# Two-stage computation of the weight scaling units in the prologue, with the QKV weight handled first

A Trainium2 kernel in raw Bass, reviewed for correctness before it was run.

## The reference

~~~python
import numpy as np
import jax
import jax.numpy as jnp
def _softmax(x, axis=-1):
    return jax.nn.softmax(x, axis=axis)
def _gelu(x):
    return jax.nn.gelu(x, approximate=True)
def _silu(x):
    return jax.nn.silu(x)
def _sigmoid(x):
    return jax.nn.sigmoid(x)
def _layernorm(x, axis=-1, eps=1e-05):
    m = jnp.mean(x, axis=axis, keepdims=True)
    v = jnp.var(x, axis=axis, keepdims=True)
    return (x - m) / jnp.sqrt(v + eps)
def _scatter_add(tgt, idx, src, axis=0):
    return tgt.at[idx].add(src)
def _segment_sum(src, seg, n):
    return jax.ops.segment_sum(src, seg, n)
kernel_name = 'mk_conv_preact_d2_conv_nhwc512_r2_5e03ec'
def setup_inputs(seed: int=0):
    np.random.seed(seed)
    _w = jnp.asarray
    def _rec_inputs():
        import jax
        import jax.numpy as jnp
        _gk = jax.random.key(seed)
        x = -0.0003929 + 0.9999 * jax.random.normal(jax.random.fold_in(_gk, 1), (8, 32, 32, 256), jnp.float32)
        return x
    x = _rec_inputs()
    def _L0_conv_setup():
        import jax, jax.numpy as jnp
        import numpy as np
        DIM = 256
        NUM_HEADS = 8
        B, NW, W = (8, 32, 32)
        key = jax.random.key(seed)
        k1, k2, k3 = jax.random.split(key, 3)
        x = jax.random.normal(k1, (B, NW, W, DIM), dtype=jnp.float32)
        w_qkv = jax.random.normal(k2, (DIM, 3 * DIM), dtype=jnp.float32) * DIM ** (-0.5)
        w_proj = jax.random.normal(k3, (DIM, DIM), dtype=jnp.float32) * DIM ** (-0.5)
        b_proj = jnp.zeros((DIM,), dtype=jnp.float32)
        return {'x': x, 'w_qkv': w_qkv, 'w_proj': w_proj, 'b_proj': b_proj}
    _L0_conv_all = _L0_conv_setup()
    _L0_conv_in = {k: v for k, v in _L0_conv_all.items() if k in ('w_qkv', 'w_proj', 'b_proj')}
    del _L0_conv_all
    def _L1_conv_setup():
        import jax, jax.numpy as jnp
        import numpy as np
        key = jax.random.key(seed)
        k1, k2, k3, k4, k5 = jax.random.split(key, 5)
        B, H, W, C = (4, 32, 32, 256)
        ratio = 8
        d = C // ratio
        x = jax.random.normal(k1, (B, H, W, C), dtype=jnp.float32)
        Wq = jax.random.normal(k2, (C, d), dtype=jnp.float32) * np.sqrt(2.0 / C)
        Wk = jax.random.normal(k3, (C, d), dtype=jnp.float32) * np.sqrt(2.0 / C)
        Wv = jax.random.normal(k4, (C, C), dtype=jnp.float32) * np.sqrt(2.0 / C)
        gamma = jax.random.normal(k5, (1,), dtype=jnp.float32)
        return {'x': x, 'Wq': Wq, 'Wk': Wk, 'Wv': Wv, 'gamma': gamma}
    _L1_conv_all = _L1_conv_setup()
    _L1_conv_in = {k: v for k, v in _L1_conv_all.items() if k in ('Wq', 'Wk', 'Wv', 'gamma')}
    del _L1_conv_all
    return {'x': x, 'L0_conv_w_qkv': _L0_conv_in['w_qkv'], 'L0_conv_w_proj': _L0_conv_in['w_proj'], 'L0_conv_b_proj': _L0_conv_in['b_proj'], 'L1_conv_Wq': _L1_conv_in['Wq'], 'L1_conv_Wk': _L1_conv_in['Wk'], 'L1_conv_Wv': _L1_conv_in['Wv'], 'L1_conv_gamma': _L1_conv_in['gamma']}
def reference(x, L0_conv_w_qkv, L0_conv_w_proj, L0_conv_b_proj, L1_conv_Wq, L1_conv_Wk, L1_conv_Wv, L1_conv_gamma):
    import jax
    import jax.numpy as jnp
    def _L0_conv_ref(x, w_qkv, w_proj, b_proj):
        import jax, jax.numpy as jnp
        import numpy as np
        DIM = 256
        NUM_HEADS = 8
        B, NW, W = (8, 32, 32)
        batch, nw, w, dim = x.shape
        heads = NUM_HEADS
        dh = dim // heads
        scale = dh ** (-0.5)
        qkv = jnp.einsum('bnwc,cd->bnwd', x, w_qkv)
        qkv = qkv.reshape(batch, nw, w, 3, heads, dh)
        qkv = jnp.transpose(qkv, (3, 0, 4, 1, 2, 5))
        q, k, v = (qkv[0], qkv[1], qkv[2])
        attn = jnp.einsum('bhnqd,bhnkd->bhnqk', q, k) * scale
        attn = jax.nn.softmax(attn, axis=-1)
        out = jnp.einsum('bhnqk,bhnkd->bhnqd', attn, v)
        out = out.reshape(batch, nw, w, dim)
        return jnp.einsum('bnwc,cd->bnwd', out, w_proj) + b_proj
    def _L1_conv_ref(x, Wq, Wk, Wv, gamma):
        import jax, jax.numpy as jnp
        import numpy as np
        B, H, W, C = x.shape
        N = H * W
        q = jnp.einsum('bhwc,cd->bhwd', x, Wq).reshape(B, N, -1)
        k = jnp.einsum('bhwc,cd->bhwd', x, Wk).reshape(B, N, -1)
        v = jnp.einsum('bhwc,cd->bhwd', x, Wv).reshape(B, N, C)
        energy = jnp.einsum('bid,bjd->bij', k, q)
        attn = jax.nn.softmax(energy, axis=-1)
        out = jnp.einsum('bij,bjc->bic', attn, v)
        out = out.reshape(B, H, W, C)
        return gamma * out
    def _gn(v, G=32, eps=1e-05):
        B_, H_, W_, C_ = v.shape
        g = v.reshape(B_, H_, W_, G, C_ // G)
        m = jnp.mean(g, axis=(1, 2, 4), keepdims=True)
        s = jnp.var(g, axis=(1, 2, 4), keepdims=True)
        return ((g - m) / jnp.sqrt(s + eps)).reshape(v.shape)
    def _ln_c(v, eps=1e-06):
        m = jnp.mean(v, axis=-1, keepdims=True)
        s = jnp.var(v, axis=-1, keepdims=True)
        return (v - m) / jnp.sqrt(s + eps)
    def _ln_t(v, eps=1e-05):
        m = jnp.mean(v, axis=-1, keepdims=True)
        s = jnp.var(v, axis=-1, keepdims=True)
        return (v - m) / jnp.sqrt(s + eps)
    def _to_tokens(v):
        B_, H_, W_, C_ = v.shape
        return v.reshape(B_, H_ * W_, C_)
    def _from_tokens(t, like):
        return t.reshape(like.shape)
    x = x + _L0_conv_ref(_gn(x), L0_conv_w_qkv, L0_conv_w_proj, L0_conv_b_proj)
    x = x + _L1_conv_ref(_gn(x), L1_conv_Wq, L1_conv_Wk, L1_conv_Wv, L1_conv_gamma)
    return x
_drawn_inputs = setup_inputs
def setup_inputs(seed=0):
    import zlib
    import numpy as np
    out = dict(_drawn_inputs(seed))
    spreads = {'L0_conv_b_proj': (0.0, 0.1)}
    factors = {}
    for name, (base, spread) in spreads.items():
        noise = np.random.default_rng([zlib.crc32(name.encode()), seed]).standard_normal(out[name].shape)
        drawn = base * np.exp(spread * noise) if base else spread * noise
        out[name] = jnp.asarray(drawn.astype(out[name].dtype))
    for name, factor in factors.items():
        out[name] = (out[name] * factor).astype(out[name].dtype)
    return out
~~~

## The kernel before

This version passed the check below.

Parts that the change does not touch are left out, as marked.

~~~python
import concourse.bass as bass
from concourse import mybir
from contextlib import ExitStack
F32 = mybir.dt.float32
F16 = mybir.dt.float16
ALU = mybir.AluOpType
ACT = mybir.ActivationFunctionType
X = mybir.AxisListType.X
P = 128
IMAGES, TOKENS, CH = 8, 1024, 256
TILES = TOKENS // P
CT = CH // P
CHUNK = 512
CHUNKS = TOKENS // CHUNK
TPC = CHUNK // P
HEADS, DH = 8, 32
WIN = 32
GROUP = 8
DVE_HIGH = (1, 3, 4)
VCOL = CH + 2
EPS = 1e-5
ROW_SCALE = 2.0 ** 15
def nth(b, per, n):
    return b * per + n
def build(nc, x, w_qkv, w_proj, b_proj, wq1, wk1, wv1, gamma, ident_d, group_d, masks_d, out):
    x_v = x.rearrange("b (t y) w c -> b t (y w) c", t=TILES)
    out_v = out.rearrange("b (t y) w c -> b t (y w) c", t=TILES)
    with ExitStack() as ctx:
        def sb(name, shape, dt=F32):
            return ctx.enter_context(nc.sbuf_tensor(name, shape, dt))
        def sem(name):
            return ctx.enter_context(nc.semaphore(name))
# ... lines 33 to 95 left out
        pa = ctx.enter_context(nc.psum_tensor("pa", [P, 4, CHUNK], F32))
        pb = ctx.enter_context(nc.psum_tensor("pb", [P, 4, CHUNK], F32))
# ... lines 98 to 228 left out
        def value_bank(b, j):
            return pb[:, 2 + j % 2, :]
        def qk_bank(b, c):
            return pb[:, 2 + c, :] if last_image(b) else pb[:, c, :]
        def energy_T_banks(b, jt):
            return pb[:, 2:4, :] if last_image(b) and jt % 2 == 1 else pb[:, 0:2, :]
        def split3(out_ap, lhs, rhs, start=True, stop=True):
            (lh, ll), (rh, rl) = lhs, rhs
            nc.tensor.matmul(out_ap, lh, rh, start=start, stop=False)
            nc.tensor.matmul(out_ap, lh, rl, start=False, stop=False)
            return nc.tensor.matmul(out_ap, ll, rh, start=False, stop=stop)
        def last_image(b):
            return isinstance(b, int) and b == IMAGES - 1
        def next_to_last(b):
            return isinstance(b, int) and b == IMAGES - 2
        def result_bank(b, it):
            if last_image(b):
                return pa[:, it, :] if it < 4 else pb[:, it - 4, :]
            if next_to_last(b) and not 4 <= it < 6:
                return pa[:, it if it < 4 else it - 4, :]
            return pb[:, 2 + it % 2, :]
        def out_banks(g):
            return pa[:, 2 * g:2 * g + 2, :].rearrange("p a (n i us) -> p (a n) us i", i=4, us=8)
# ... lines 252 to 258 left out
        def k_spread(eng, b, c):
# ... lines 260 to 262 left out
            eng.nop(nofuse=True)
            cols = slice(c * CHUNK, (c + 1) * CHUNK)
            for r in range(4):
                rows = slice(32 * r, 32 * r + 32)
                eng.dma_start(diag[rows, :, r, cols], qkT[rows, 2:4, cols]).then_inc(a_kd[c], 16)
        def p_spread(eng, b, c, ws=range(4)):
            eng.wait_ge(a_pt, nth(b, 2, c + 1))
# ... lines 270 to 272 left out
            for w in ws:
                rows = slice(32 * w, 32 * w + 32)
                eng.dma_start(diag[rows, c, w, :], pT[rows, c, :]).then_inc(a_pd[c], 16)
        def a_regroup_part(eng, landed, u, ns):
            eng.wait_ge(a_ol, nth(0, 2, 2))
            eng.nop(nofuse=True)
            for n in ns:
                r, s = 2 * u + n // 4, n % 4
                eng.dma_start(o_dst[32 * s:32 * s + 32, r], o_src[32 * r:32 * r + 32, :, s]).then_inc(landed[u], 16)
        def a_regroup(eng, landed, b, rs):
            eng.wait_ge(a_ol, nth(b, 2, 2))
            eng.nop(nofuse=True)
            after(eng, a_y, nth(b, 4, 0))
            eng.nop(nofuse=True)
            for r in rs:
                for s in range(4):
                    eng.dma_start(o_dst[32 * s:32 * s + 32, r], o_src[32 * r:32 * r + 32, :, s]).then_inc(landed, 16)
        def b_stacks(eng, landed, b, ns=range(4)):
            eng.wait_ge(b_qkl, nth(b, 2, 2))
            eng.nop(nofuse=True)
            after(eng, b_st, nth(b, 8, 0))
            eng.nop(nofuse=True)
            for n in ns:
                to, frm = ((q_stack[0:64, :], qk_hl[0:64, :]), (k_stack[32:96, :], qk_hl[64:128, :]),
                           (q_stack[64:96, :], qk_hl[0:32, :]), (k_stack[0:32, :], qk_hl[64:96, :]))[n]
                eng.dma_start(to, frm).then_inc(landed, 16)
        block = ctx.enter_context(nc.Block())
        @block.sync
        def _(sp):
            sp.dma_start(ident[:], ident_d).then_inc(s_turn, 16)
            def load(b):
                for c in range(CHUNKS):
                    after(sp, n_["a"]["tr"], nth(b, 4, 0))
                    sp.nop(nofuse=True)
                    after(sp, a_xb, nth(b, 1, 0))
                    sp.nop(nofuse=True)
                    src = x_v[b] if isinstance(b, int) else x_v[bass.ds(b, 1)].rearrange("o t p c -> (o t) p c")
                    sp.dma_start(xin[:, c * TPC:(c + 1) * TPC, :],
                                 src[c * TPC:(c + 1) * TPC].rearrange("t p c -> p t c")).then_inc(a_load[c], 16)
            def first(i, b, o, m, f):
                if m: p_spread(sp, i + 1, 0)
                if o: store_pair(sp, i - 1, 0)
                if m: p_spread(sp, i + 1, 1)
                for j in (1, 2):
                    if o: store_pair(sp, i - 1, j)
            def second(i, b, o, m, f):
                more = f and not (isinstance(i, int) and i + 3 >= IMAGES)
                if m: a_regroup(sp, a_ox, i + 1, (0, 1) if last_image(i + 1) else range(4))
                if more and not m: load(i + 3)
                if f: k_spread(sp, i + 2, 0)
                if f: k_spread(sp, i + 2, 1)
                if more and m: load(i + 3)
                if m: b_stacks(sp, b_stack, i + 1, (0, 2) if last_image(i + 1) else range(4))
            sp.dma_start(xin[:, 0:TPC, :], x_v[0, 0:TPC].rearrange("t p c -> p t c")).then_inc(a_load[0], 16)
            for n, w in enumerate((wq1, wq1, wk1, wk1)):
                sp.dma_start(wqk1_f[:, :, n * 32:(n + 1) * 32], w.rearrange("(a p) n -> p a n", p=P)).then_inc(s_wqk1, 16)
            sp.dma_start(wp_f, w_proj.rearrange("(a p) n -> p a n", p=P)).then_inc(s_wp, 16)
            load(1)
            sp.wait_ge(s_pool, 2)
            sp.nop(nofuse=True)
            k_spread(sp, 0, 0)
            k_spread(sp, 0, 1)
            p_spread(sp, 0, 0, (0, 1))
            p_spread(sp, 0, 1, (0, 1))
            k_spread(sp, 1, 0)
            for u in range(2):
                a_regroup_part(sp, a_fx, u, (0, 3, 6))
            k_spread(sp, 1, 1)
            load(2)
            b_stacks(sp, b_stack, 0, (0, 2))
            p_spread(sp, 1, 0)
            p_spread(sp, 1, 1)
            all_steps(sp, first, second)
            for j in range(4):
                sp.wait_ge(b_out[j], nth(IMAGES, 16, 0))
        @block.tensor
        def _(pe):
            def transposes(k, b, jobs):
                u = bufs[k]
                for j in jobs:
                    c, ct = divmod(j, CT)
                    if k == "a":
                        pe.wait_ge(a_load[c], nth(b, 16, 16))
                        if image(b, 1):
                            pe.wait_ge(s_unit, 1)
                        else:
                            after(pe, a_sub, nth(b, 2, 0))
                    else:
                        pe.wait_ge(a_x1, nth(b, 4, 2 * (c + 1)))
                        if j < 2:
                            after(pe, b_vl, nth(b, 4, j - 1))
                        else:
                            pe.wait_ge(u["s_xt"], nth(b, 4, j - 1))
                    for t in range(TPC):
                        last = nc.tensor.transpose(turn_bank(k, b, j)[:, t * P:(t + 1) * P],
                                                   u["src"][:, c * TPC + t, ct * P:(ct + 1) * P], ident[:])
                    last.then_inc(u["s_tr"], 1)
            def group_mean(k, b):
                u = bufs[k]
                pe.wait_ge(u["s_mv"], nth(b, 2, 2))
                nc.tensor.matmul(group_bank(k, b, 0), group_avg[:], u["mv"][:, :, 0], start=True, stop=True).then_inc(u["s_gm"], 1)
            def group_var(k, b):
                u = bufs[k]
                pe.wait_ge(u["s_var"], nth(b, 1, 1))
                nc.tensor.matmul(group_bank(k, b, 1), group_avg[:], u["e"][:], start=True, stop=True).then_inc(u["s_gv"], 1)
            def project_T(out_ap, wh, wl, cols, c, nh, nl):
                tok = slice(c * CHUNK, (c + 1) * CHUNK)
                for ct in range(CT):
                    last = split3(out_ap, (wh[:, ct, cols], wl[:, ct, cols]), (nh[:, ct, tok], nl[:, ct, tok]),
                                  start=(ct == 0), stop=(ct == CT - 1))
                return last
            def project(out_ap, lhs, wh, wl, cols):
                for ct in range(CT):
                    last = split3(out_ap, (lhs[0][:, ct], lhs[1][:, ct]), (wh[:, ct, cols], wl[:, ct, cols]),
                                  start=(ct == 0), stop=(ct == CT - 1))
                return last
            def a_project_qk(b, c, ds):
                for d in ds:
# ... lines 391 to 399 left out
                    else:
                        pe.wait_ge(a_x1, nth(b, 4, d - 3))
                    project_T(pa[:, d, :], wqkv_h, wqkv_l, slice(d * P, (d + 1) * P), c, a_nh, a_nl).then_inc(a_qk, 1)
            def a_project_v(b, js):
                for j in js:
# ... lines 405 to 412 left out
                    for t in range(2):
                        tok = slice((2 * j + t) * P, (2 * j + t + 1) * P)
                        last = project(pb[:, j % 2, t * CH:(t + 1) * CH], (a_nh[:, :, tok], a_nl[:, :, tok]),
                                       wqkv_h, wqkv_l, slice(2 * CH, 3 * CH))
                    last.then_inc(a_v, 1)
            def a_scores(b, cs=range(CHUNKS)):
# ... lines 419 to 426 left out
                for t in range(cs[0] * TPC, (cs[-1] + 1) * TPC):
                    for g in range(2):
                        for w in range(4):
                            n = t * 4 + w
                            tok = slice(n * WIN, (n + 1) * WIN)
                            col = (2 * (t % 2) + g) * P
                            last = nc.tensor.matmul(pa[32 * w:32 * w + 32, t // 2, col:col + P].rearrange("p (r k) -> p r k", r=4),
# ... lines 434 to 482 left out
            def b_project_qk(b, b_next, c):
# ... lines 484 to 488 left out
                else:
                    after(pe, b_exp, nth(b, 8, 0))
                project_T(qk_bank(b, c), wqk1_h, wqk1_l, slice(0, P), c, b_nh, b_nl).then_inc(b_qk, 1)
            def b_project_v(b, js):
                for j in js:
# ... lines 494 to 609 left out
            def next_to_last_second(i):
# ... lines 611 to 626 left out
                outputs_behind(i, (0, 1, 2), range(4))
                group_mean("b", i + 1)
                outputs_behind(i, (3,), (0, 1))
                group_var("b", i + 1)
# ... lines 631 to 646 left out
            def second(i, b, o, m, f):
# ... lines 648 to 655 left out
                if b: b_energy_T(i, 1)
                if f: a_project_qk(i + 2, 0, (1,))
                if b and not f: b_project_v(i, (3,))
                if b: b_energy_T(i, 2)
                if f: a_project_qk(i + 2, 0, (2, 3))
                if b: b_energy_T(i, 3)
                if f: a_project_qk(i + 2, 1, (0,))
                if b: b_energy_T(i, 4)
                if b and f and not image(i, 0): b_project_v(i, (3,))
                if f: a_project_qk(i + 2, 1, (1,))
                if b: b_energy_T(i, 5)
                if m: a_projection(i + 1, f, (0, 1))
                if b: b_energy_T(i, 6)
                if m: a_projection(i + 1, f, (2,))
                if m: transposes("b", i + 1, (0, 1))
                if m: a_projection(i + 1, f, (3,))
                if b: b_energy_T(i, 7)
                if f: a_project_qk(i + 2, 1, (2,))
                if f: a_project_qk(i + 2, 1, (3,))
                if m: transposes("b", i + 1, (2, 3))
                for j in range(4):
                    if m and j == 2: group_var("b", i + 1)
                    if f: a_project_v(i + 2, (j,))
                    if m and j == 0: group_mean("b", i + 1)
                if f: a_scores(i + 2)
                for c in range(CHUNKS):
                    if m: b_project_qk(i + 1, f, c)
            pe.wait_ge(s_turn, 16)
            transposes("a", 0, range(4))
            pe.wait_ge(s_group, 16)
            group_mean("a", 0)
            group_var("a", 0)
            pe.wait_ge(s_wmax, 1)
            nc.tensor.transpose(pb[0:5, 0, 0:P], wmax[:], ident[:]).then_inc(s_wmaxT, 1)
            pe.wait_ge(s_diag, 1)
            nc.tensor.matmul(pb[:, 1, 0:5], ones5[:], wmax_diag[:], start=True, stop=True).then_inc(s_unit_ps, 1)
            transposes("a", 1, range(4))
            pe.wait_ge(s_ready, 1)
            a_project_qk(0, 0, range(4))
            a_project_qk(0, 1, (0, 1))
            group_mean("a", 1)
            a_project_qk(0, 1, (2, 3))
            a_project_v(0, (0,))
            group_var("a", 1)
            a_project_v(0, (1, 2, 3))
            a_scores(0)
            a_project_qk(1, 0, range(4))
            a_project_v(1, (0,))
            a_project_qk(1, 1, range(4))
            a_project_v(1, (1,))
            a_output(0, True, 0)
            a_output(0, True, 1)
            a_project_v(1, (2, 3))
            a_scores(1, (0,))
            pe.wait_ge(s_ready, 5)
            a_projection(0, True, range(4))
            transposes("b", 0, (0, 1))
            a_scores(1, (1,))
            transposes("b", 0, (2, 3))
            group_mean("b", 0)
            group_var("b", 0)
            pe.wait_ge(s_pool, 6)
            pe.wait_ge(s_ident, 1)
            for c in range(CHUNKS):
                b_project_qk(0, True, c)
# ... lines 721 to 723 left out
            b_project_v(0, (2,))
            group_mean("a", 2)
            b_project_v(0, (3,))
            b_energy(0, 1, True)
# ... lines 728 to 736 left out
        def _(act):
            def copy_T(k, b, jobs):
                u = bufs[k]
                for j in jobs:
# ... lines 741 to 744 left out
                    nc.scalar.activation(u["xT"][:, ct, c * CHUNK:(c + 1) * CHUNK], turn_bank(k, b, j), ACT.Copy).then_inc(u["s_xt"], 1)
            def normalise(k, b, chunks=range(CHUNKS)):
                u = bufs[k]
                act.wait_ge(u["s_nb"], nth(b, 1, 1))
# ... lines 749 to 758 left out
            def a_copy_q(b, c):
                for d in range(2):
                    act.wait_ge(a_qk, nth(b, 8, 4 * c + d + 1))
                    after(act, a_s, nth(b, 2, 0))
                    nc.scalar.activation(qkT[:, d, c * CHUNK:(c + 1) * CHUNK], pa[:, d, :], ACT.Copy, scale=f_q[:, 0:1]).then_inc(a_qe, 1)
            def a_copy_v(b, js):
                for j in js:
                    act.wait_ge(a_v, nth(b, 4, j + 1))
                    after(act, a_o, nth(b, 1, 0))
                    nc.scalar.activation(v_tok[:, 2 * j:2 * j + 2, :].rearrange("p t n -> p (t n)"), pb[:, j % 2, :], ACT.Copy).then_inc(a_ve, 1)
            def a_exponential(b, c):
                act.wait_ge(a_sub, nth(b, 2, c + 1))
# ... lines 771 to 786 left out
            def b_rows_in(b):
                act.wait_ge(b_row, nth(b, 1, 1))
                nc.scalar.activation(k_stack[96:98, :], pb[96:98, 0:2, :].rearrange("p a n -> p (a n)"), ACT.Copy).then_inc(b_rows, 1)
            def b_exponential(b, jt):
                act.wait_ge(b_st, nth(b, 8, jt + 1))
                after(act, b_el, nth(b, 8, jt - 1))
                src = energy_T_banks(b, jt).rearrange("p a n -> p (a n)")
                if jt not in DVE_HIGH:
                    nc.scalar.activation(e_h[:, jt, :], src, ACT.Exp, scale=f_energy[:, 0:1])
                nc.scalar.activation(e32[:, jt % 2, :], src, ACT.Exp, scale=f_energy[:, 0:1]).then_inc(b_exp, 1)
            def b_scaled(b, it):
                if last_image(b) and it == 7: return
# ... lines 799 to 804 left out
            def first(i, b, o, m, f):
                if m: a_exponential(i + 1, 1)
                if o: b_scaled(i - 1, 0)
                if f: copy_T("a", i + 2, range(4))
                for it in range(1, 5):
                    if o: b_scaled(i - 1, it)
                if f: normalise("a", i + 2, (0,))
                if o: b_scaled(i - 1, 5)
                if f: normalise("a", i + 2, (1,))
                if o: b_scaled(i - 1, 6)
                if m: a_out_high(i + 1)
                if o: b_scaled(i - 1, 7)
                if last_image(i): b_v_high(i, range(3))
            def second(i, b, o, m, f):
# ... lines 819 to 828 left out
                if f: a_copy_q(i + 2, 0)
                if b: b_exponential(i, 3)
                if b: b_exponential(i, 4)
                if b and f and not image(i, 0): b_v_high(i, (3,))
                if f: a_copy_q(i + 2, 1)
                if next_to_last(i):
                    copy_T("b", i + 1, range(4))
                    b_exponential(i, 5)
                    normalise("b", i + 1)
                    b_exponential(i, 6)
                    b_qk_high(i + 1)
                    b_exponential(i, 7)
                    return
                if b: b_exponential(i, 5)
                if b: b_exponential(i, 6)
                if m: copy_T("b", i + 1, (0, 1))
                if b: b_exponential(i, 7)
                if m: copy_T("b", i + 1, (2, 3))
                if f: a_copy_v(i + 2, (0, 1, 2))
                if m: normalise("b", i + 1, (0,))
                if f: a_copy_v(i + 2, (3,))
                if m: normalise("b", i + 1, (1,))
                if m: b_qk_high(i + 1)
                if f: a_exponential(i + 2, 0)
            act.dma_start(xin[:, TPC:, :], x_v[0, TPC:].rearrange("t p c -> p t c")).then_inc(a_load[1], 16)
            act.dma_start(group_avg[:], group_d).then_inc(s_group, 16)
            act.dma_start(bias[:], b_proj.rearrange("(o n) -> o n", o=1).broadcast_to([P, CH])).then_inc(s_bias, 16)
            act.dma_start(wqkv_f, w_qkv.rearrange("(a p) n -> p a n", p=P)).then_inc(s_wqkv, 16)
            act.dma_start(masks[:], masks_d).then_inc(s_const, 16)
            act.dma_start(gam[:], gamma.rearrange("(o n) -> o n", o=1).broadcast_to([P, 1])).then_inc(s_const, 16)
            act.dma_start(wv1_f, wv1.rearrange("(a p) n -> p a n", p=P)).then_inc(s_wv1, 16)
            def weights_high(ns):
                for n in ns:
                    w, h, l, u = scaled[n]
                    nc.scalar.activation(h, w, ACT.Copy, scale=unit_inv[:, u:u + 1]).then_inc(s_high, 1)
            copy_T("a", 0, range(4))
            normalise("a", 0, (0,))
            act.wait_ge(s_unit, 1)
            weights_high((0,))
            normalise("a", 0, (1,))
            a_copy_q(0, 0)
            copy_T("a", 1, range(4))
            a_copy_q(0, 1)
            a_copy_v(0, (0, 1))
            weights_high(range(1, 5))
            a_copy_v(0, (2, 3))
            normalise("a", 1, (0,))
            a_exponential(0, 0)
            normalise("a", 1, (1,))
            a_exponential(0, 1)
            a_copy_q(1, 0)
            p_spread(act, 0, 0, (2, 3))
            p_spread(act, 0, 1, (2, 3))
            a_copy_q(1, 1)
            a_out_high(0)
            a_copy_v(1, (0, 1))
            for u in range(2):
                a_regroup_part(act, a_fx, u, (1, 4, 7))
            a_copy_v(1, (2, 3))
            copy_T("b", 0, range(4))
            a_exponential(1, 0)
            normalise("b", 0)
            a_exponential(1, 1)
            b_qk_high(0)
            copy_T("a", 2, (0, 1, 2))
            b_stacks(act, b_stack, 0, (1, 3))
            copy_T("a", 2, (3,))
            b_v_high(0, range(4))
            normalise("a", 2)
            a_out_high(1)
            all_steps(act, first, second)
        @block.vector
        def _(dve):
            def stats(k, b, chunks=range(CHUNKS)):
                u = bufs[k]
                for c in chunks:
# ... lines 905 to 911 left out
                for ct in range(CT):
                    nc.vector.bn_aggr(u["mv"][:, ct, :], u["st"][:, ct].rearrange("p c s -> p (c s)")).then_inc(u["s_mv"], 1)
            def group_mean(k, b):
                u = bufs[k]
                dve.wait_ge(u["s_gm"], nth(b, 1, 1))
                nc.vector.tensor_scalar(u["gm"][:], group_bank(k, b, 0), -1.0, None, ALU.mult).then_inc(u["s_gmc"], 1)
                dve.wait_ge(u["s_gmc"], nth(b, 1, 1))
                nc.vector.tensor_tensor(u["d"][:], u["mv"][:, :, 0], u["gm"][:], ALU.add).then_inc(u["s_dev"], 1)
                dve.wait_ge(u["s_dev"], nth(b, 1, 1))
                nc.vector.tensor_tensor(u["e"][:], u["d"][:], u["d"][:], ALU.mult).then_inc(u["s_sq"], 1)
                dve.wait_ge(u["s_sq"], nth(b, 1, 1))
                nc.vector.tensor_tensor(u["e"][:], u["e"][:], u["mv"][:, :, 1], ALU.add).then_inc(u["s_var"], 1)
            def group_scale(k, b):
                u = bufs[k]
                dve.wait_ge(u["s_gv"], nth(b, 1, 1))
                nc.vector.tensor_scalar(u["ve"][:], group_bank(k, b, 1), EPS, None, ALU.add).then_inc(u["s_ve"], 1)
            def b_norm_split(b):
                for c in range(CHUNKS):
                    for ct in range(CT):
                        j = c * CT + ct
                        cols = slice(c * CHUNK, (c + 1) * CHUNK)
                        dve.wait_ge(n_["b"]["xn"], nth(b, 4, j + 1))
                        after(dve, b_v, nth(b, 4, 0))
                        nc.vector.tensor_copy(b_nh[:, ct, cols], b_xT[:, ct, cols]).then_inc(n_["b"]["nh"], 1)
                        dve.wait_ge(n_["b"]["nh"], nth(b, 4, j + 1))
                        nc.vector.tensor_tensor(b_nl[:, ct, cols], b_xT[:, ct, cols], b_nh[:, ct, cols], ALU.subtract).then_inc(n_["b"]["nl"], 1)
            def a_copy_k(b, c):
                for d in range(2, 4):
# ... lines 940 to 942 left out
            def a_row_max(b, c):
                dve.wait_ge(a_s, nth(b, 2, c + 1))
                s = pa[:, 2 * c:2 * c + 2, :].rearrange("p a (n k) -> p (a n) k", k=WIN)
                nc.vector.tensor_reduce(a_rmax[:, c, :], s, X, ALU.max).then_inc(a_max, 1)
            def a_subtract(b, c):
                s = pa[:, 2 * c:2 * c + 2, :].rearrange("p a (n k) -> p (a n) k", k=WIN)
# ... lines 949 to 956 left out
            def a_row_sum(b, c):
                dve.wait_ge(a_exp, nth(b, 2, c + 1))
                nc.vector.tensor_reduce(a_rsum[:, c, :], s32[:, c, :].rearrange("p (n k) -> p n k", k=WIN), X, ALU.add).then_inc(a_sum, 1)
                dve.wait_ge(a_sum, nth(b, 2, c + 1))
                nc.vector.reciprocal(a_rinv[:, c, :], a_rsum[:, c, :]).then_inc(a_inv, 1)
            def a_transpose(b, c):
                dve.wait_ge(a_prob, nth(b, 2, c + 1))
# ... lines 964 to 968 left out
            def a_residual(b, js):
                dve.wait_ge(a_xb, nth(b, 1, 1))
                after(dve, n_["b"]["tr"], nth(b, 4, 0))
                for j in js:
                    after(dve, b_copy, nth(b, 4, j - 3))
                    dve.wait_ge(a_y, nth(b, 4, j + 1))
                    nc.vector.scalar_tensor_tensor(x1[:, 2 * j:2 * j + 2, :].rearrange("p t n -> p (t n)"), proj_bank(b, j), f_proj[:, 0:1],
                                                   xb[:, 2 * j:2 * j + 2, :].rearrange("p t n -> p (t n)"), ALU.mult, ALU.add).then_inc(a_x1, 1)
            def b_qk_low(b, cs=range(CHUNKS)):
                after(dve, b_stack, nth(b, 64, 0))
                for c in cs:
                    dve.wait_ge(b_qkh, nth(b, 2, c + 1))
                    cols = slice(c * CHUNK, (c + 1) * CHUNK)
                    nc.vector.scalar_tensor_tensor(qk_hl[:, cols], qk_h[:, cols], masks[:, 0:1], qk_bank(b, c),
                                                   ALU.mult, ALU.add).then_inc(b_qkl, 1)
            def b_v_low(b, js):
                for j in js:
# ... lines 986 to 988 left out
            def b_maximum(b, it):
                dve.wait_ge(b_s, nth(b, 8, it + 1))
                nc.vector.tensor_reduce(max_neg[:, it:it + 1], energy_banks(b, it).rearrange("p a n -> p (a n)"),
                                        X, ALU.max, negate=True).then_inc(b_max, 1)
            def b_max_split(b):
                dve.wait_ge(b_max, nth(b, 8, 8))
                nc.vector.tensor_scalar(max_hl[:, :, 0], max_neg[:], 1.0 / ROW_SCALE, None, ALU.mult).then_inc(b_mxh, 1)
                dve.wait_ge(b_mxh, nth(b, 1, 1))
                nc.vector.scalar_tensor_tensor(max_hl[:, :, 1], max_neg[:], 1.0 / ROW_SCALE, max_hl[:, :, 0],
                                               ALU.mult, ALU.subtract).then_inc(b_mxl, 1)
            def b_exp_low(b, jt):
                dve.wait_ge(b_exp, nth(b, 8, jt + 1))
# ... lines 1001 to 1004 left out
            def b_factor(b, it):
                dve.wait_ge(b_pv, nth(b, 8, it + 1))
                nc.vector.reciprocal(y_inv[:, it:it + 1], result_bank(b, it)[:, CH:CH + 1]).then_inc(b_yinv, 1)
                dve.wait_ge(b_yinv, nth(b, 8, it + 1))
                nc.vector.tensor_tensor(y_fac[:, it:it + 1], y_inv[:, it:it + 1], f_out[:, 0:1], ALU.mult).then_inc(b_yfac, 1)
            def b_finish(b, it):
                dve.wait_ge(b_yfac, nth(b, 8, it + 1))
                dve.wait_ge(b_copy, nth(b, 4, it // 2 + 1))
                dve.wait_ge(b_y, nth(b, 8, it))
                nc.vector.scalar_tensor_tensor(y[:, it, :], result_bank(b, it)[:, 0:CH], y_fac[:, it:it + 1], y[:, it, :],
                                               ALU.mult, ALU.add).then_inc(b_y, 1)
            def last_first(i):
                b_maximum(i, 0)
# ... lines 1018 to 1034 left out
            def first(i, b, o, m, f):
# ... lines 1036 to 1053 left out
                if b: b_maximum(i, 4)
                if f: group_scale("a", i + 2)
                if b: b_maximum(i, 5)
                if o: b_factor(i - 1, 5)
# ... lines 1058 to 1063 left out
            def next_to_last_second(i):
# ... lines 1065 to 1074 left out
                a_residual(i + 1, (2, 3))
                stats("b", i + 1)
                group_mean("b", i + 1)
                group_scale("b", i + 1)
                b_exp_low(i, 4)
                b_norm_split(i + 1)
# ... lines 1081 to 1084 left out
            def second(i, b, o, m, f):
# ... lines 1086 to 1098 left out
                if b: b_exp_low(i, 4)
                if b and f and not image(i, 0): b_v_low(i, (3,))
                if m: a_residual(i + 1, (0,))
                if b: b_exp_low(i, 5)
                if m: a_residual(i + 1, (1, 2))
                if b: b_exp_low(i, 6)
                if m: a_residual(i + 1, (3,))
                if m: stats("b", i + 1, (0,))
                if f: a_copy_k(i + 2, 1)
                if m: stats("b", i + 1, (1,))
                if m: group_mean("b", i + 1)
                if b: b_exp_low(i, 7)
                if m: group_scale("b", i + 1)
                if m: b_norm_split(i + 1)
                if f: a_maximum(i + 2, 0)
                if m: b_qk_low(i + 1)
            chain = [0]
            def link(ins):
                chain[0] += 1
                ins.then_inc(s_chain, 1)
                dve.wait_ge(s_chain, chain[0])
            def weight_maximum(ns):
                for n, w, landed, count in ((0, wqkv_f, s_wqkv, 16), (1, wp_f, s_wp, 16), (2, wqk1_f[:, :, 0:32], s_wqk1, 64),
                                            (3, wqk1_f[:, :, 64:96], s_wqk1, 64), (4, wv1_f, s_wv1, 16))[ns]:
                    dve.wait_ge(landed, count)
                    last = nc.vector.tensor_reduce(wmax[:, n:n + 1], w, mybir.AxisListType.XY, ALU.max, apply_absolute_value=True)
                return last
            stats("a", 0)
            group_mean("a", 0)
            weight_maximum(slice(0, 1))
            group_scale("a", 0)
            weight_maximum(slice(1, 5)).then_inc(s_wmax, 1)
            dve.wait_ge(s_turn, 16)
            nc.vector.tensor_copy(ident_h[:], ident[:]).then_inc(s_ident, 1)
            dve.wait_ge(s_const, 32)
            dve.wait_ge(s_wmaxT, 1)
            link(nc.vector.tensor_reduce(wmax_all[:], pb[0:5, 0, 0:P], X, ALU.max))
            link(nc.vector.tensor_scalar(wmax_all[:], wmax_all[:], 1e-30, 2.0, ALU.max, ALU.mult))
            link(nc.vector.memset(ones5[:], 1.0))
            nc.vector.tensor_scalar(wmax_diag[:], ident[0:5, 0:5], wmax_all[:, 0:1], None, ALU.mult).then_inc(s_diag, 1)
            dve.wait_ge(s_unit_ps, 1)
            link(nc.vector.tensor_copy(unit[:], pb[:, 1, 0:5]))
            nc.vector.reciprocal(unit_inv[:], unit[:]).then_inc(s_unit, 1)
            link(nc.vector.scalar_tensor_tensor(f_q[:], unit[:, 0:1], DH ** -0.5, unit[:, 0:1], ALU.mult, ALU.mult))
            link(nc.vector.tensor_tensor(f_proj[:], unit[:, 0:1], unit[:, 1:2], ALU.mult))
            link(nc.vector.tensor_tensor(f_energy[:], unit[:, 2:3], unit[:, 3:4], ALU.mult))
            link(nc.vector.tensor_tensor(f_out[:], unit[:, 4:5], gam[:], ALU.mult))
            def weights_low(ns):
                for n in ns:
                    w, h, l, u = scaled[n]
                    dve.wait_ge(s_high, n + 1)
                    nc.vector.scalar_tensor_tensor(l, w, unit_inv[:, u:u + 1], h, ALU.mult, ALU.subtract).then_inc(s_ready, 1)
            weights_low((0,))
            a_copy_k(0, 0)
            stats("a", 1)
            group_mean("a", 1)
            a_copy_k(0, 1)
            group_scale("a", 1)
            weights_low(range(1, 5))
            a_maximum(0, 0)
            a_maximum(0, 1)
            a_row_sum(0, 0)
            a_row_sum(0, 1)
            a_copy_k(1, 0)
            a_transpose(0, 0)
            a_transpose(0, 1)
            a_copy_k(1, 1)
            a_out_low(0, 0)
            a_out_low(0, 1)
            a_row_max(1, 0)
            a_residual(0, range(4))
            a_subtract(1, 0)
            stats("b", 0)
            group_mean("b", 0)
            group_scale("b", 0)
            a_row_sum(1, 0)
            b_norm_split(0)
            a_maximum(1, 1)
            b_qk_low(0, (0,))
            a_transpose(1, 0)
            b_qk_low(0, (1,))
            a_row_sum(1, 1)
            b_v_low(0, (0,))
            stats("a", 2, (0,))
            b_v_low(0, (1,))
            b_maximum(0, 0)
            stats("a", 2, (1,))
            group_mean("a", 2)
            b_v_low(0, (2,))
            group_scale("a", 2)
            b_v_low(0, (3,))
            b_maximum(0, 1)
# ... lines 1191 to 1196 left out
        def _(pool):
            def rstd(k, b):
# ... lines 1199 to 1201 left out
                pool.wait_ge(u["s_r"], nth(b, 1, 1))
                nc.gpsimd.tensor_tensor(u["nb"][:], u["gm"][:], u["r"][:], ALU.mult).then_inc(u["s_nb"], 1)
            def a_norm_low(b, chunks):
                for c in chunks:
                    for ct in range(CT):
                        j = c * CT + ct
                        cols = slice(c * CHUNK, (c + 1) * CHUNK)
                        pool.wait_ge(n_["a"]["nh"], nth(b, 4, j + 1))
                        pool.nop(nofuse=True)
                        pool.wait_ge(n_["a"]["xn"], nth(b, 4, j + 1))
                        pool.nop(nofuse=True)
                        nc.gpsimd.tensor_tensor(a_nl[:, ct, cols], a_xT[:, ct, cols], a_nh[:, ct, cols], ALU.subtract).then_inc(n_["a"]["nl"], 1)
            def add_bias(b):
                for c in range(CHUNKS):
# ... lines 1216 to 1218 left out
            def a_probabilities(b, c):
                pool.wait_ge(a_inv, nth(b, 2, c + 1))
                v = s32[:, c, :].rearrange("p (n k) -> p n k", k=WIN)
                nc.gpsimd.tensor_tensor(v, v, a_rinv[:, c, :].unsqueeze(2).broadcast_to([P, 32, WIN]), ALU.mult).then_inc(a_prob, 1)
            def b_keep(b, j):
                pool.wait_ge(a_x1, nth(b, 4, j + 1))
# ... lines 1225 to 1285 left out
_INS = ["x", "L0_conv_w_qkv", "L0_conv_w_proj", "L0_conv_b_proj", "L1_conv_Wq", "L1_conv_Wk", "L1_conv_Wv", "L1_conv_gamma"]
def kernel(**inputs):
# ... lines 1288 to 1300 left out
    args = [nc.dram_tensor(name, a.shape, _mybir.dt.from_np(a.dtype), kind="ExternalInput").ap() for name, a in arrays.items()]
    out = nc.dram_tensor("out_0", (IMAGES, 32, 32, CH), _mybir.dt.float32, kind="ExternalOutput").ap()
# ... lines 1303 to 1306 left out
~~~

## The change

The prologue derives one scale ("unit") per weight matrix from its absolute maximum, then splits each scaled weight into high and low halves. This version treats the QKV weight alone first: its load moves to the head of the sync queue, and its maximum, unit, reciprocal and high half run before the statistics of image 0. The other four weights follow as a second round through a shared `weight_unit(k, ns)` helper on the tensor and vector engines, with its own pair of PSUM banks. The aim is that the high half of the QKV weight no longer waits for every weight to arrive.

~~~diff
--- before.py
+++ after.py
@@ -298,8 +298,9 @@
                 eng.dma_start(to, frm).then_inc(landed, 16)
         block = ctx.enter_context(nc.Block())
         @block.sync
         def _(sp):
+            sp.dma_start(wqkv_f, w_qkv.rearrange("(a p) n -> p a n", p=P)).then_inc(s_wqkv, 16)
             sp.dma_start(ident[:], ident_d).then_inc(s_turn, 16)
             def load(b):
                 for c in range(CHUNKS):
                     after(sp, n_["a"]["tr"], nth(b, 4, 0))
@@ -353,9 +354,9 @@
                     c, ct = divmod(j, CT)
                     if k == "a":
                         pe.wait_ge(a_load[c], nth(b, 16, 16))
                         if image(b, 1):
-                            pe.wait_ge(s_unit, 1)
+                            pe.wait_ge(s_unit, 2)
                         else:
                             after(pe, a_sub, nth(b, 2, 0))
                     else:
                         pe.wait_ge(a_x1, nth(b, 4, 2 * (c + 1)))
@@ -679,17 +680,21 @@
                     if m and j == 0: group_mean("b", i + 1)
                 if f: a_scores(i + 2)
                 for c in range(CHUNKS):
                     if m: b_project_qk(i + 1, f, c)
+            def weight_unit(k, ns):
+                n = len(ns)
+                pe.wait_ge(s_wmax, k + 1)
+                nc.tensor.transpose(pb[0:n, 2 * k, 0:P], wmax[:, ns[0]:ns[-1] + 1], ident[:]).then_inc(s_wmaxT, 1)
+                pe.wait_ge(s_diag, k + 1)
+                nc.tensor.matmul(pb[:, 2 * k + 1, 0:n], ones5[0:n, :], wmax_diag[0:n, 0:n], start=True, stop=True).then_inc(s_unit_ps, 1)
             pe.wait_ge(s_turn, 16)
+            weight_unit(0, (0,))
             transposes("a", 0, range(4))
             pe.wait_ge(s_group, 16)
             group_mean("a", 0)
             group_var("a", 0)
-            pe.wait_ge(s_wmax, 1)
-            nc.tensor.transpose(pb[0:5, 0, 0:P], wmax[:], ident[:]).then_inc(s_wmaxT, 1)
-            pe.wait_ge(s_diag, 1)
-            nc.tensor.matmul(pb[:, 1, 0:5], ones5[:], wmax_diag[:], start=True, stop=True).then_inc(s_unit_ps, 1)
+            weight_unit(1, (1, 2, 3, 4))
             transposes("a", 1, range(4))
             pe.wait_ge(s_ready, 1)
             a_project_qk(0, 0, range(4))
             a_project_qk(0, 1, (0, 1))
@@ -852,25 +857,24 @@
                 if f: a_exponential(i + 2, 0)
             act.dma_start(xin[:, TPC:, :], x_v[0, TPC:].rearrange("t p c -> p t c")).then_inc(a_load[1], 16)
             act.dma_start(group_avg[:], group_d).then_inc(s_group, 16)
             act.dma_start(bias[:], b_proj.rearrange("(o n) -> o n", o=1).broadcast_to([P, CH])).then_inc(s_bias, 16)
-            act.dma_start(wqkv_f, w_qkv.rearrange("(a p) n -> p a n", p=P)).then_inc(s_wqkv, 16)
             act.dma_start(masks[:], masks_d).then_inc(s_const, 16)
             act.dma_start(gam[:], gamma.rearrange("(o n) -> o n", o=1).broadcast_to([P, 1])).then_inc(s_const, 16)
             act.dma_start(wv1_f, wv1.rearrange("(a p) n -> p a n", p=P)).then_inc(s_wv1, 16)
             def weights_high(ns):
                 for n in ns:
                     w, h, l, u = scaled[n]
                     nc.scalar.activation(h, w, ACT.Copy, scale=unit_inv[:, u:u + 1]).then_inc(s_high, 1)
-            copy_T("a", 0, range(4))
-            normalise("a", 0, (0,))
             act.wait_ge(s_unit, 1)
             weights_high((0,))
-            normalise("a", 0, (1,))
+            copy_T("a", 0, range(4))
+            normalise("a", 0)
             a_copy_q(0, 0)
             copy_T("a", 1, range(4))
             a_copy_q(0, 1)
             a_copy_v(0, (0, 1))
+            act.wait_ge(s_unit, 2)
             weights_high(range(1, 5))
             a_copy_v(0, (2, 3))
             normalise("a", 1, (0,))
             a_exponential(0, 0)
@@ -1122,34 +1126,39 @@
                                             (3, wqk1_f[:, :, 64:96], s_wqk1, 64), (4, wv1_f, s_wv1, 16))[ns]:
                     dve.wait_ge(landed, count)
                     last = nc.vector.tensor_reduce(wmax[:, n:n + 1], w, mybir.AxisListType.XY, ALU.max, apply_absolute_value=True)
                 return last
-            stats("a", 0)
-            group_mean("a", 0)
-            weight_maximum(slice(0, 1))
-            group_scale("a", 0)
-            weight_maximum(slice(1, 5)).then_inc(s_wmax, 1)
-            dve.wait_ge(s_turn, 16)
-            nc.vector.tensor_copy(ident_h[:], ident[:]).then_inc(s_ident, 1)
-            dve.wait_ge(s_const, 32)
-            dve.wait_ge(s_wmaxT, 1)
-            link(nc.vector.tensor_reduce(wmax_all[:], pb[0:5, 0, 0:P], X, ALU.max))
-            link(nc.vector.tensor_scalar(wmax_all[:], wmax_all[:], 1e-30, 2.0, ALU.max, ALU.mult))
-            link(nc.vector.memset(ones5[:], 1.0))
-            nc.vector.tensor_scalar(wmax_diag[:], ident[0:5, 0:5], wmax_all[:, 0:1], None, ALU.mult).then_inc(s_diag, 1)
-            dve.wait_ge(s_unit_ps, 1)
-            link(nc.vector.tensor_copy(unit[:], pb[:, 1, 0:5]))
-            nc.vector.reciprocal(unit_inv[:], unit[:]).then_inc(s_unit, 1)
-            link(nc.vector.scalar_tensor_tensor(f_q[:], unit[:, 0:1], DH ** -0.5, unit[:, 0:1], ALU.mult, ALU.mult))
-            link(nc.vector.tensor_tensor(f_proj[:], unit[:, 0:1], unit[:, 1:2], ALU.mult))
-            link(nc.vector.tensor_tensor(f_energy[:], unit[:, 2:3], unit[:, 3:4], ALU.mult))
-            link(nc.vector.tensor_tensor(f_out[:], unit[:, 4:5], gam[:], ALU.mult))
             def weights_low(ns):
                 for n in ns:
                     w, h, l, u = scaled[n]
                     dve.wait_ge(s_high, n + 1)
                     nc.vector.scalar_tensor_tensor(l, w, unit_inv[:, u:u + 1], h, ALU.mult, ALU.subtract).then_inc(s_ready, 1)
+            def weight_unit(k, ns):
+                n, cols = len(ns), slice(ns[0], ns[-1] + 1)
+                dve.wait_ge(s_wmaxT, k + 1)
+                link(nc.vector.tensor_reduce(wmax_all[0:n, :], pb[0:n, 2 * k, 0:P], X, ALU.max))
+                link(nc.vector.tensor_scalar(wmax_all[0:n, :], wmax_all[0:n, :], 1e-30, 2.0, ALU.max, ALU.mult))
+                nc.vector.tensor_scalar(wmax_diag[0:n, 0:n], ident[0:n, 0:n], wmax_all[0:n, 0:1], None, ALU.mult).then_inc(s_diag, 1)
+                dve.wait_ge(s_unit_ps, k + 1)
+                link(nc.vector.tensor_copy(unit[:, cols], pb[:, 2 * k + 1, 0:n]))
+                nc.vector.reciprocal(unit_inv[:, cols], unit[:, cols]).then_inc(s_unit, 1)
+            link(nc.vector.memset(ones5[:], 1.0))
+            weight_maximum(slice(0, 1)).then_inc(s_wmax, 1)
+            dve.wait_ge(s_turn, 16)
+            nc.vector.tensor_copy(ident_h[:], ident[:]).then_inc(s_ident, 1)
+            weight_unit(0, (0,))
+            stats("a", 0)
+            group_mean("a", 0)
+            weight_maximum(slice(1, 3))
+            group_scale("a", 0)
+            weight_maximum(slice(3, 5)).then_inc(s_wmax, 1)
+            dve.wait_ge(s_const, 32)
             weights_low((0,))
+            weight_unit(1, (1, 2, 3, 4))
+            link(nc.vector.scalar_tensor_tensor(f_q[:], unit[:, 0:1], DH ** -0.5, unit[:, 0:1], ALU.mult, ALU.mult))
+            link(nc.vector.tensor_tensor(f_proj[:], unit[:, 0:1], unit[:, 1:2], ALU.mult))
+            link(nc.vector.tensor_tensor(f_energy[:], unit[:, 2:3], unit[:, 3:4], ALU.mult))
+            link(nc.vector.tensor_tensor(f_out[:], unit[:, 4:5], gam[:], ALU.mult))
             a_copy_k(0, 0)
             stats("a", 1)
             group_mean("a", 1)
             a_copy_k(0, 1)
~~~

## The check

The check is the build for the chip, then a run in the instruction-level simulator with its race detector on. The run must end, and the outputs must be finite and agree with the reference within bounds. The ways it can end:

A. it passes
B. a data race: two accesses to the same memory (SBUF, PSUM or DRAM) that nothing orders, a PSUM bank conflict among them
C. a semaphore race: a wait that different increments can meet, or an increment or clear that is not ordered with a wait and can change what the wait sees
D. deadlock or hang: instructions wait on each other for ever, whether the build finds the cycle, the simulator stops, or the run times out
E. NaN or inf turns up in an output or on the way
F. wrong values: finite, but they differ from the reference by more than the check allows
G. a read of memory that was never written or still holds another tile's data, or an access out of bounds
H. the build refuses the kernel: no space, an operand or instruction that the hardware rules do not allow, or a check of the builder such as low-precision accumulation
I. the chip stops the program with an error

## The review, before the run

**Semaphore counts.** `s_wmax`, `s_wmaxT`, `s_diag`, `s_unit_ps` and `s_unit` now each reach 2. Each has one incrementing engine, and the waits are `k + 1`. `transposes("a", 1)` was raised to `s_unit` 2. ACT waits for 1 before `weights_high((0,))` and for 2 before `weights_high(range(1, 5))`. These match.

**Deadlock.**
- PE runs `weight_unit(0)` before `transposes("a", 0)`.
- DVE runs it before `stats("a", 0)`.
- ACT waits for `s_unit` 1 before `copy_T("a", 0)`.
- In round 1, DVE first needs `s_high` 1, which ACT gives early. PE is then waiting for `s_wmax` 2 or `s_diag` 2.

No cycle found.

**PSUM.** Round 0 uses pb banks 0 and 1.
- Image 0's transposes appear to go to `pa`, because the general case guards them with `a_sub`. They then do not meet DVE's read of `pb[:, 1, 0:1]`.
- `group_mean("a", 0)` waits for `s_mv`, which DVE raises after round 0.
- Round 1 writes banks 2 and 3 after `s_wmax` 2. DVE raises that after `group_scale("a", 0)`, so the group banks have been read.
- Image 1's transposes follow `s_unit` 2, after the last read of bank 3.

**Small buffers.**
- `wmax_diag` and `wmax_all` are rewritten in round 1 only after DVE has seen `s_unit_ps` 1.
- The `ones5` memset precedes `s_wmax` 1.
- The `[0:n]` slices read only what was written. One-column operands look legal.
- `unit_inv[:, 0:1]` reaches `weights_low((0,))` through `s_unit`, ACT and `s_high`. Columns 1 to 4 take the same path with count 2.

**Weights.** `wqkv_f` still has one load, 16 increments and the same waits.

**The factors f_q, f_proj, f_energy and f_out.** `f_proj` and `f_out` are read by DVE itself after `link`. `f_energy` is read much later by ACT, behind `s_ready` 5.

`f_q` is different. ACT reads it in `a_copy_q` as `scale=f_q[:, 0:1]`, and the only wait there that counts is `act.wait_ge(a_qk, ...)`. For b=0, `after(act, a_s, nth(b, 2, 0))` has count 0. So the write of `f_q` must reach ACT through PE.

In the old order DVE wrote `f_q` through `link`, then ran `weights_low((0,))`, which raised `s_ready` to 1. PE ran `pe.wait_ge(s_ready, 1)` before `a_project_qk(0, 0, ...)`, which raised `a_qk`. That chain carried the write.

In the new order DVE runs `weights_low((0,))` first, so `s_ready` becomes 1. Then comes `weight_unit(1, ...)`, whose reciprocal raises `s_unit` to 2, and only then `link(... f_q ...)`. The newest DVE event PE has seen before the first projection is `s_unit` 2, one instruction before the write of `f_q`.

The `link` increment goes to `s_chain`, and in the code shown only DVE waits on it. ACT's own earlier waits (`s_unit` 1, the transposes, `s_nb`) are all older. Pool's inputs for image 0 come from `group_scale("a", 0)`, older still. The next DVE event after `f_q` that PE could wait for is `a_copy_k(0, 0)`, which itself needs `a_qk`, the `link` increments on `s_chain` aside.

So DVE's write and ACT's read of `f_q` in `a_copy_q(0, 0)` have nothing between them. In time the write probably wins, since PE still has sixteen transposes and a projection to do. The value would then be right, with no NaN. A detector that follows semaphores should still report it.

Placing `f_q` before `weights_low((0,))` would close this, since it needs only `unit[:, 0:1]`. The hidden lines of `a_project_qk` could hold a wait that helps, but the old version needed none there.

**Least trusted place:** the write of `f_q` after `weights_low((0,))`.

A 9%, B 82%, C 1%, D 3%, E 1%, F 1%, G 2%, H 1%, I 0%

Forecast: B

## The result

The version failed with a data race.

~~~text
RaceCondition: Single-core race (core 0)
READ(f_q) without proper synchronization with prior op WRITE(f_q) which is DVE instruction #30, but this READ is only synchronized with DVE instructions through #29.
Prior Instruction I-6162 : DVE TensorScalarPtr out=[dt.float32@f_q_set:[[1, 128], [1, 1]]] in=[dt.float32@unit_set:[[5, 128], [1, 1]], 0.1767766952966369, dt.float32@unit_set:[[5, 128], [1, 1]]] op0=AluOpType.mult reverse0=False op1=AluOpType.mult reverse1=False apply_transpose=False is_tensor_scalar_addr=False is_scalar_tensor_tensor=True is_tensor_tensor_scan=False negate_second_output=False  update:S[s_chain]++1
Current Instruction I-5121 : ACT Activation wait:S[a_qk]>=1 out=[dt.float32@qkT_set:[[4096, 128], [1, 512]]] in=[dt.float32@pa_set:[[2048, 128], [1, 512]], 0, dt.float32@f_q_set:[[1, 128], [1, 1]], 0] func=ActivationFunctionType.Copy  update:S[a_qe]++1
~~~

## The repair

A later version passed the same check. Against the failing version:

~~~diff
--- before.py
+++ after.py
@@ -1146,21 +1146,21 @@
             dve.wait_ge(s_turn, 16)
             nc.vector.tensor_copy(ident_h[:], ident[:]).then_inc(s_ident, 1)
             weight_unit(0, (0,))
             stats("a", 0)
             group_mean("a", 0)
             weight_maximum(slice(1, 3))
             group_scale("a", 0)
             weight_maximum(slice(3, 5)).then_inc(s_wmax, 1)
             dve.wait_ge(s_const, 32)
+            link(nc.vector.scalar_tensor_tensor(f_q[:], unit[:, 0:1], DH ** -0.5, unit[:, 0:1], ALU.mult, ALU.mult))
             weights_low((0,))
             weight_unit(1, (1, 2, 3, 4))
-            link(nc.vector.scalar_tensor_tensor(f_q[:], unit[:, 0:1], DH ** -0.5, unit[:, 0:1], ALU.mult, ALU.mult))
             link(nc.vector.tensor_tensor(f_proj[:], unit[:, 0:1], unit[:, 1:2], ALU.mult))
             link(nc.vector.tensor_tensor(f_energy[:], unit[:, 2:3], unit[:, 3:4], ALU.mult))
             link(nc.vector.tensor_tensor(f_out[:], unit[:, 4:5], gam[:], ALU.mult))
             a_copy_k(0, 0)
             stats("a", 1)
             group_mean("a", 1)
             a_copy_k(0, 1)
             group_scale("a", 1)
             weights_low(range(1, 5))
~~~

## Why

**The fault.** `f_q` is written by the vector engine and read by the scalar engine in `a_copy_q` as `scale=f_q[:, 0:1]`. That reader has no wait aimed at `f_q`. Its wait is `act.wait_ge(a_qk, nth(b, 8, 4 * c + d + 1))`, which is 1 for b=0, c=0, d=0. `after(act, a_s, nth(b, 2, 0))` has count 0 there. ACT's earlier waits in the printed code all answer to DVE work older than the write. The write can therefore reach ACT only through whatever the tensor engine had seen of DVE when it raised `a_qk`.

**The old order.** DVE ran the `f_q` line, waited on it through `link`, and later ran `weights_low((0,))`, which raised `s_ready` to 1. PE ran `pe.wait_ge(s_ready, 1)` and then `a_project_qk(0, 0, range(4))`. So `a_qk` at 1 carried the write of `f_q`.

**The new order.** The change put `weights_low((0,))` ahead of `weight_unit(1, (1, 2, 3, 4))`, and left the `f_q` line behind both. `s_ready` 1 now says nothing about `f_q`. The latest DVE event PE takes in before the first projection, in the printed code, is the raised wait `pe.wait_ge(s_unit, 2)` in the transposes of image 1. That increment comes from the last line of `weight_unit(1, ...)`, `nc.vector.reciprocal(unit_inv[:, cols], unit[:, cols]).then_inc(s_unit, 1)`. The next DVE instruction in code order is the write of `f_q`.

**The message.** The tool names the write as DVE instruction #30 and says the read is synchronised "through #29". Instruction #29 is thus the reciprocal directly before the `f_q` line. The write shows `update:S[s_chain]++1`, a semaphore on which only DVE waits in the printed code. The reader shows `wait:S[a_qk]>=1`, which is the d=0 trip of `a_copy_q(0, 0)`.

**The repair.** It moves one line: `link(nc.vector.scalar_tensor_tensor(f_q[:], ...))` now stands after `dve.wait_ge(s_const, 32)` and before `weights_low((0,))`.

- Its input `unit[:, 0:1]` is ready there, because `weight_unit(0, (0,))` wrote it under a `link`.
- DVE waits on `s_chain` for the write before it issues `weights_low((0,))`. `s_ready` 1 therefore follows the write, and PE's wait on it carries the write on through `a_qk` to ACT.
- `s_unit` 2 now follows the write as well, which gives a second path through the transposes of image 1.

This is a cure and not a silencing. The diff moves the line together with its own `link` wait and changes nothing else; the old order of `f_q` before `s_ready` 1 was restored, and that version passed the same check.

`f_proj`, `f_energy` and `f_out` each need at least one of columns 1 to 4 of `unit`, which `weight_unit(1, ...)` writes, and stay where they were. They have nothing to do with the fault, and neither has the moved load of `wqkv_f`. The position after the `s_const` wait does not matter, since `f_q` uses neither `masks` nor `gam`.

**Not settled.** The message shown names one race. Whether `a_copy_q(0, 1)` would also have been reported is not shown, and some of the lines of `a_project_qk` that may hold waits are left out. A wait on `s_chain` in ACT before the first `a_copy_q` might also have ordered the pair, but that was not run.

## On a chip

The chip has the same missing order, since the Trainium skill ("Trainium Architecture — The Big Picture") says engines run in parallel and synchronise only through semaphores; a lost race would scale the affected q slice of `qkT` by whatever `f_q` held before. By the code it would probably be won: after `s_unit` 2 PE still has sixteen transposes and the first projection, while DVE has one `[128, 1]` operation. No chip run was shown.

## The review in hindsight

The review named the right buffer, pair of engines and letter. The deciding step was to ask, for each of the four factors that had moved, which engine reads it and by what chain. It then saw that the newest DVE event PE has seen is "`s_unit` 2, one instruction before the write of `f_q`". The tool's #29 and #30 agree with that exactly. The fix it offered, placing `f_q` before `weights_low((0,))`, is the one that passed.

One statement went further than the printed code. "The next DVE event after `f_q` that PE could wait for is `a_copy_k(0, 0)`, which itself needs `a_qk`" rests on a wait whose line is left out. The conclusion did not depend on it, and the review did say that hidden lines of `a_project_qk` might hold a helpful wait.

## What to carry to other kernels

When instructions are reordered on one engine, list every result written between the old and new place of each semaphore increment, and find who reads it on another engine. A reader with no wait of its own may depend on an increment that only happened to come later, passed on through a third engine. Compare the reader's newest known instruction with the write: being one instruction short is already a race. Raising the waits on the renumbered semaphores need not cover results that were carried by a different one.
